# A change to a kernel

A Trainium2 kernel in raw Bass. Each change is traced through the code before it is run; then its result is given, and at the end why.

## The inputs

From the reference program:

~~~python
kernel_name = 'mk_flamingo_gated_d1_seqx_r4_ff72a6'
~~~

The reference program's inputs, by name, type and shape:

~~~text
x: float32 [4, 512, 512]
ctx_1024: float32 [4, 512, 256]
g_xattn: float32 [1]
g_ffn: float32 [1]
L0_xattn_Wq: float32 [128, 256]
L0_xattn_bq: float32 [128]
L0_xattn_Wk: float32 [128, 256]
L0_xattn_bk: float32 [128]
L0_ffn_gate_w: float32 [8, 512]
L0_ffn_router_bias: float32 [8]
L0_ffn_W1: float32 [8, 512, 352]
L0_ffn_W3: float32 [8, 512, 352]
L0_ffn_W2: float32 [8, 352, 512]
L0_ffn_sw1: float32 [704, 512]
L0_ffn_sw3: float32 [704, 512]
L0_ffn_sw2: float32 [512, 704]
~~~

## The kernel

This version passes the check below. Parts that the changes do not touch are left out, as marked.

~~~python
from contextlib import ExitStack
import concourse.bass as bass
from concourse import mybir
P = 128
B, L, D = 4, 512, 512
C, DQ = 256, 128
E, F = 8, 352
KC = D // P
CC = C // P
TB = L // P
TT = B * TB
FCH = [128, 128, 96]
W13, W2C = KC * 2 * F, len(FCH) * D
WC = W13 + W2C
PIECES = [(0, W13 // 2), (W13 // 2, W13 // 2), (W13, W2C)]
PARTS = 8
# ... lines 17 to 22 stand in the diff
X3 W2 A3 U4 V3 M0 X4 M1 W3 U5 V4 M2 X5 R0 R1 M3 W4 T0 T1 U6 V5 X6 W5 G0 G1 R2 R3 U7 V6 X7 T2 T3 W6 V7
W7 G2 G3""".split()
F32, F32R = mybir.dt.float32, mybir.dt.float32r
I32, U32 = mybir.dt.int32, mybir.dt.uint32
# ... lines 27 to 38 stand in the diff
        place = {"at": (nc.sbuf_base + 31) // 32 * 32}
        def sb(name, shape, dt, at=None):
            n = 4
            for s in shape[1:]:
                n *= s
            off = place["at"] if at is None else at
            t = nc.alloc_sbuf_tensor_at(name, shape, dt, offset=off)
            if at is None:
                place["at"] += (n + 31) // 32 * 32
            return t
        acc = sb("acc", [P, TT * D], F32)
# ... lines 50 to 56 left out
        tg = sb("tg", [P, 2], F32)
# ... lines 58 to 70 left out
        rsum = sb("rsum", [P, TB], F32)
        iota_e = sb("iota_e", [P, E], F32)
        iota_t = sb("iota_t", [P, RT + 1], F32)
        iota_k = sb("iota_k", [P, TT], F32)
        below = sb("below", [P, E, E], F32)
# ... lines 76 to 81 stand in the diff
        gT_l = sb("gT_l", [P, 3, P], F32R)
        raw_at = place["at"]
        raw = sb("raw", [P, RAW], F32)
        ring_h_last = place["at"] + 4 * (RING - 1) * WC
        ring_h = sb("ring_h", [P, RING * WC], F32R)
        ring_l_last = place["at"] + 4 * (RING - 1) * WC
        ring_l = sb("ring_l", [P, RING * WC], F32R)
        xTs_h = sb("xTs_h", [P, TB, D], F32R)
        xTs_l = sb("xTs_l", [P, TB, D], F32R)
        arena = place["at"]
        place["at"] = ring_h_last
        ctx_h = sb("ctx_h", [P, CC, L], F32R)
        ctx_l = sb("ctx_l", [P, CC, L], F32R)
        qk_h = sb("qk_h", [P, 2, L], F32R)
        qk_l = sb("qk_l", [P, 2, L], F32R)
        assert place["at"] <= ring_h_last + 4 * WC
        place["at"] = ring_l_last
        lnxT_h = sb("lnxT_h", [P, TB, L], F32R)
        lnxT_l = sb("lnxT_l", [P, TB, L], F32R)
        assert place["at"] <= ring_l_last + 4 * WC
        place["at"] = raw_at + 4 * 2 * PART
        att = sb("att", [P, 2, L], F32)
        wqk_f = att[:, :, :].rearrange("p a b -> p (a b)")[:, 0:CC * 2 * DQ]
        wqk_h = sb("wqk_h", [P, CC, 2 * DQ], F32R)
        wqk_l = sb("wqk_l", [P, CC, 2 * DQ], F32R)
        assert place["at"] <= raw_at + 4 * RAW
        place["at"] = arena
        attT_h = sb("attT_h", [P, TB, L], F32R)
# ... lines 110 to 123 stand in the diff
        idx8 = sb("idx8", [P, TT, 8], U32)
        idxf = sb("idxf", [P, TT, 2], F32)
        one_hot = [sb(f"one_hot{k}", [P, TT, E], F32) for k in range(2)]
        mask = sb("mask", [P, TT * E], F32R)
        ones = sb("ones", [P, P], F32R)
# ... lines 129 to 146 stand in the diff
        bank = [es.enter_context(nc.psum_tensor(f"bank{i}", [P, 512], F32)) for i in range(8)]
        s_const = sem("s_const")
        s_pool_c = sem("s_pool_c")
        s_zero = sem("s_zero")
        s_fill = sem("s_fill")
        s_wqk_h, s_wqk_l = sem("s_wqk_h"), sem("s_wqk_l")
        s_tanh = sem("s_tanh")
        s_x, s_ctx = sem("s_x"), sem("s_ctx")
        s_ctx_h, s_ctx_l = sem("s_ctx_h"), sem("s_ctx_l")
        s_q_ps, s_q_h, s_q_l = sem("s_q_ps"), sem("s_q_h"), sem("s_q_l")
        s_bn1, s_rstd1, s_lnx = sem("s_bn1"), sem("s_rstd1"), sem("s_lnx")
        s_lx_ps, s_lx_h, s_lx_l = sem("s_lx_ps"), sem("s_lx_h"), sem("s_lx_l")
        s_e_ps, s_max, s_exp, s_rsum, s_att = (sem(f"s_{n}") for n in ("e_ps", "max", "exp", "rsum", "att"))
        s_at_ps, s_at_h, s_at_l = sem("s_at_ps"), sem("s_at_h"), sem("s_at_l")
        s_xm_ps, s_x1 = sem("s_xm_ps"), sem("s_x1")
        s_bn2, s_rstd2, s_xn = sem("s_bn2"), sem("s_rstd2"), sem("s_xn")
        s_xn_st = [sem(f"s_xn_st{k}") for k in range(2)]
        s_xt_ps, s_xt_h, s_xt_l = sem("s_xt_ps"), sem("s_xt_h"), sem("s_xt_l")
        s_lg_ps, s_lg = sem("s_lg_ps"), sem("s_lg")
        s_dve, s_pool = sem("s_dve"), sem("s_pool")
        s_score = sem("s_score")
        s_mask, s_rank_ps, s_route, s_slot = sem("s_mask"), sem("s_rank_ps"), sem("s_route"), sem("s_slot")
        s_xd = [sem(f"s_xd{k}") for k in range(4)]
        s_sc = [sem(f"s_sc{k}") for k in range(4)]
        s_wraw = [sem(f"s_wraw{k}") for k in range(3)]
        s_whi = [sem(f"s_whi{k}") for k in range(3)]
        s_wlo, s_shared = sem("s_wlo"), sem("s_shared")
        s_xs = [sem(f"s_xs{k}") for k in range(2)]
        s_xT_ps, s_xT_h, s_xT_l = sem("s_xT_ps"), sem("s_xT_h"), sem("s_xT_l")
        s_h1, s_h3, s_silu, s_g = sem("s_h1"), sem("s_h3"), sem("s_silu"), sem("s_g")
# ... lines 177 to 186 stand in the diff
        b_rank = bank[6:8]
        f = lambda ap: ap.bitcast(F32)
        def wait_alone(eng, semaphore, value):
            value = eng.to_reg(value)
            eng.wait_ge(s_pool_c, 2)
            eng.wait_ge(semaphore, value)
        block = es.enter_context(nc.Block())
        @block.sync
        def _(sp):
            ctx_t = ctxT.rearrange("b (c p) l -> p b c l", p=P)
            def load_ctx(b):
                dst = ctx_f[:, :].rearrange("p (o c l) -> p o c l", o=1, c=CC)
                sp.dma_start(dst, ctx_t[:, bass.ds(b, 1)]).then_inc(s_ctx, 16)
            def load_x(b):
                dst = acc[:, b * TB * D:(b + 1) * TB * D].rearrange("p (t d) -> p t d", t=TB)
# ... lines 202 to 207 stand in the diff
            sp.dma_start(bias_qk[:, :], bqk).then_inc(s_const, 16)
            sp.dma_start(gw_f[:, :].rearrange("p (c n) -> p c n", c=KC), gwT.rearrange("(c p) n -> p c n", p=P)).then_inc(s_const, 16)
            sp.dma_start(rb[:, :], rbias).then_inc(s_const, 16)
            sp.dma_start(gate_in[:, :], gates).then_inc(s_const, 16)
            for b in range(1, B):
                sp.wait_ge(s_x, 16 * b)
                load_x(b)
            def attention_io(b, more):
                if more:
                    sp.wait_ge(s_ctx_l, b + 1)
                    load_ctx(b + 1)
                for t in range(TB):
                    sp.wait_ge(s_xn, b * TB + (t + 1))
# ... lines 221 to 234 stand in the diff
            for t in range(TT):
# ... lines 236 to 272 stand in the diff
            gp.memset(neg_half[:, :], -0.5).then_inc(s_pool_c, 1)
            imprecise = dict(channel_multiplier=0, allow_small_or_imprecise_dtypes=True)
# ... lines 275 to 283 stand in the diff
                    gp.memset(step_r[:, e - 1:e], 1.0 - RING)
            gp.affine_select(out=below[:, :, :], in_=below[:, :, :], compare_op=ALU.is_gt, fill=0.0,
                             base=0, pattern=[[1, E], [-1, E]], channel_multiplier=0)
            gp.affine_select(out=upper_f[:, :], in_=upper_f[:, :], compare_op=ALU.is_gt, fill=0.0,
                             base=0, pattern=[[1, P]], channel_multiplier=-1).then_inc(s_pool_c, 1)
            def context_lo(b):
                pool.wait_ge(s_ctx_h, b + 1)
                gp.tensor_tensor(ctx_l[:, :, :].rearrange("p c l -> p (c l)"), ctx_f[:, :],
                                 f(ctx_h[:, :, :].rearrange("p c l -> p (c l)")), ALU.subtract).then_inc(s_ctx_l, 1)
            def rstd_1(b):
                wait_alone(pool, s_bn1, b + 1)
                gp.tensor_scalar(ve[:, :], mv[:, :, 1], EPS, None, ALU.add).then_inc(s_pool, 1)
                gp.tensor_scalar(mv[:, :, 0], mv[:, :, 0], -1.0, None, ALU.mult).then_inc(s_pool, 1)
                pool.wait_ge(s_pool, b * 9 + 2)
                gp.tensor_tensor(rstd[:, :], ve[:, :], neg_half[:, :], ALU.pow).then_inc(s_pool, 1)
                pool.wait_ge(s_pool, b * 9 + 3)
                gp.tensor_tensor(nb[:, :], mv[:, :, 0], rstd[:, :], ALU.mult).then_inc(s_rstd1, 1)
            def rstd_2(b, t):
                two = slice(t, t + 2)
                wait_alone(pool, s_bn2, b * TB + (t + 2))
                gp.tensor_scalar(ve2[:, two], mv2[:, two, 1], EPS, None, ALU.add).then_inc(s_pool, 1)
                gp.tensor_scalar(mv2[:, two, 0], mv2[:, two, 0], -1.0, None, ALU.mult).then_inc(s_pool, 1)
                pool.wait_ge(s_pool, b * 9 + (5 + 3 * (t // 2)))
                gp.tensor_tensor(rstd2[:, two], ve2[:, two], neg_half[:, two], ALU.pow).then_inc(s_pool, 1)
                pool.wait_ge(s_pool, b * 9 + (6 + 3 * (t // 2)))
                gp.tensor_tensor(nb2[:, two], mv2[:, two, 0], rstd2[:, two], ALU.mult).then_inc(s_rstd2, 1)
            def load_part(i):
                if i >= 2:
                    pool.wait_ge(s_shared, i - 1)
                part = slice(i * PART, (i + 1) * PART)
                pool.dma_start(raw[:, i % 2 * PART:(i % 2 + 1) * PART], wall[:, part]).then_inc(s_wraw[i % 2], 16)
                pool.dma_start(ring_h[:, part], wall[:, part]).then_inc(s_whi[i % 2], 16)
            def split_part(i):
                part = slice(i * PART, (i + 1) * PART)
                pool.wait_ge(s_wraw[i % 2], 16 * (i // 2 + 1))
                pool.wait_ge(s_whi[i % 2], 16 * (i // 2 + 1))
                gp.tensor_tensor(ring_l[:, part], raw[:, i % 2 * PART:(i % 2 + 1) * PART], f(ring_h[:, part]),
                                 ALU.subtract).then_inc(s_shared, 1)
# ... lines 322 to 334 left out
            with pool.Fori(1, B) as b:
                context_lo(b)
                rstd_1(b)
                rstd_2(b, 0)
# ... lines 339 to 387 stand in the diff
            act.wait_ge(s_const, 16 * 5)
            a.activation(wqk_h[:, :, :].rearrange("p c n -> p (c n)"), wqk_f, ACT.Copy).then_inc(s_wqk_h, 1)
            a.activation(gw_h[:, :], gw_f[:, :], ACT.Copy).then_inc(s_wqk_h, 1)
            a.activation(tg[:, :], gate_in[:, :], ACT.Tanh).then_inc(s_tanh, 1)
            def copy_hi(dst, src, ready, count, done):
                act.wait_ge(ready, count)
                a.activation(dst, src, ACT.Copy).then_inc(done, 1)
            def hidden(u):
                act.wait_ge(s_h1, u + 1)
                act.wait_ge(s_g, u + 1)
                a.activation(silu[:, :], b_h1[:, 0:F], ACT.Tanh, scale=0.5).then_inc(s_th, 1)
            def gT_hi(u):
                act.wait_ge(s_gT_ps, u + 1)
                a.activation(gT_h[:, :, :].rearrange("p c n -> p (c n)")[:, 0:2 * P], b_gT[:, 0:2 * P], ACT.Copy)
                a.activation(gT_h[0:FCH[2], 2, :], b_gT[0:FCH[2], 2 * P:3 * P], ACT.Copy).then_inc(s_gT_h, 1)
            def attention(b, shared):
                def tile(t):
                    return acc[:, bass.ds(b * TB * D + t * D, D)]
                def stage_N(t):
# ... lines 407 to 410 left out
                    a.activation(rows[:, t % 2, :], tile(t), ACT.Identity, bias=nb[:, t:t + 1],
                                 scale=rstd[:, t:t + 1]).then_inc(s_lnx, 1)
# ... lines 413 to 415 left out
                def stage_L(t):
                    copy_hi(lnxT_h[:, :, t * P:(t + 1) * P], b_of[f"L{t}"][:, :].rearrange("p (c l) -> p c l", c=TB),
# ... lines 418 to 422 left out
                def stage_D(t):
                    act.wait_ge(s_rsum, b * TB + (t + 1))
                    a.activation(att[:, t % 2, :], att[:, t % 2, :], ACT.Copy, scale=rsum[:, t:t + 1]).then_inc(s_att, 1)
# ... lines 426 to 428 left out
                def stage_R(t):
# ... lines 430 to 433 left out
                    a.activation(rows[:, t % 2, :], tile(t), ACT.Identity, bias=nb2[:, t:t + 1],
                                 scale=rstd2[:, t:t + 1]).then_inc(s_xn, 1)
# ... lines 436 to 442 left out
                a.activation(ctx_h[:, :, :].rearrange("p c l -> p (c l)"), ctx_f[:, :], ACT.Copy).then_inc(s_ctx_h, 1)
# ... lines 444 to 446 left out
            act.sem_inc(s_g, 1)
            act.sem_inc(s_ycp, 2)
            attention(0, False)
            with act.Fori(1, B) as b:
                attention(b, True)
            act.wait_ge(s_lg, B)
            act.wait_ge(s_xn_st[0], 16 + 16 * TT // 2)
            act.wait_ge(s_xn_st[1], 16 + 16 * TT // 2)
            act.wait_ge(s_fill, 16)
            a.activation(score[:, :, :].rearrange("p t e -> p (t e)"), logits[:, :], ACT.Sigmoid).then_inc(s_score, 1)
            u0 = 8 * (B - 1)
# ... lines 458 to 465 left out
            def xT_hi(n):
                act.wait_ge(s_xT_ps, n + 1)
                a.activation(xT_h[:, :, :].rearrange("p c n -> p (c n)"), b_xT[:, :], ACT.Copy).then_inc(s_xT_h, 1)
# ... lines 469 to 471 left out
            xT_hi(1)
            def routed(t, k, j, nxt, turn):
                if nxt:
                    hidden_silu(t + (2 * TT + 1))
# ... lines 476 to 489 stand in the diff
            chain = {"n": 0}
            def link(ins, base=0):
                chain["n"] += 1
                ins.then_inc(s_dve, 1)
                if isinstance(base, int):
                    dve.wait_ge(s_dve, base + chain["n"])
                else:
                    wait_alone(dve, s_dve, base + chain["n"])
            dve.wait_ge(s_wqk_h, 2)
            v.tensor_tensor(wqk_l[:, :, :].rearrange("p c n -> p (c n)"), wqk_f,
                            f(wqk_h[:, :, :].rearrange("p c n -> p (c n)")), ALU.subtract).then_inc(s_wqk_l, 1)
            v.tensor_tensor(gw_l[:, :], gw_f[:, :], f(gw_h[:, :]), ALU.subtract).then_inc(s_wqk_l, 1)
            dve.wait_ge(s_tanh, 1)
            per_b = 1 + TB
            def half(u):
                dve.wait_ge(s_th, u + 1)
                v.scalar_tensor_tensor(out=silu[:, :], in0=silu[:, :], scalar=1.0, in1=b_h1[:, 0:F],
                                       op0=ALU.add, op1=ALU.mult).then_inc(s_silu, 1)
            def shared_product(u):
                dve.wait_ge(s_silu, u + 2)
                dve.wait_ge(s_h3, u + 1)
                v.scalar_tensor_tensor(out=g[:, :], in0=silu[:, :], scalar=0.5, in1=b_h3[:, 0:F],
                                       op0=ALU.mult, op1=ALU.mult).then_inc(s_g, 1)
            def gT_lo(u):
                dve.wait_ge(s_gT_h, u + 1)
                v.tensor_tensor(gT_l[:, :, :].rearrange("p c n -> p (c n)")[:, 0:2 * P], b_gT[:, 0:2 * P],
                                f(gT_h[:, :, :].rearrange("p c n -> p (c n)")[:, 0:2 * P]), ALU.subtract)
                v.tensor_tensor(gT_l[0:FCH[2], 2, :], b_gT[0:FCH[2], 2 * P:3 * P], f(gT_h[0:FCH[2], 2, :]),
                                ALU.subtract).then_inc(s_gT_l, 1)
            def add_shared(n):
                tile = acc[:, bass.ds(n * D, D)]
                dve.wait_ge(s_y, n + 1)
                v.scalar_tensor_tensor(out=tile, in0=b_y[0][:, :], scalar=tg[:, 1:2], in1=tile,
                                       op0=ALU.mult, op1=ALU.add).then_inc(s_yacc, 1)
            def copy_logits(b):
                dve.wait_ge(s_lg_ps, b + 1)
                v.tensor_copy(logits[:, bass.ds(b * TB * E, TB * E)], b_of["G"][:, 0:TB * E]).then_inc(s_lg, 1)
            def sub_hi(dst, src, hi, ready, count, done):
                dve.wait_ge(ready, count)
                v.tensor_tensor(dst, src, f(hi), ALU.subtract).then_inc(done, 1)
            def attention(b, shared):
# ... lines 531 to 536 left out
                def stage_Q(k):
                    dve.wait_ge(s_q_h, b * 2 + (k + 1))
                    v.scalar_tensor_tensor(out=qk_l[:, k, :], in0=b_of[f"Q{k}"][:, :], scalar=bias_qk[:, k:k + 1],
                                           in1=f(qk_h[:, k, :]), op0=ALU.add, op1=ALU.subtract).then_inc(s_q_l, 1)
# ... lines 541 to 543 left out
                def stage_E(t):
                    dve.wait_ge(s_e_ps, b * TB + (t + 1))
                    v.tensor_reduce(nmax[:, t:t + 1], b_of[f"E{t}"][:, :], AX, ALU.max, negate=True).then_inc(s_max, 1)
# ... lines 547 to 552 left out
                def stage_M(t):
                    dve.wait_ge(s_xm_ps, b * TB + (t + 1))
                    v.scalar_tensor_tensor(out=tile(t), in0=b_of[f"M{t}"][:, :], scalar=tg[:, 0:1], in1=tile(t),
                                           op0=ALU.mult, op1=ALU.add).then_inc(s_x1, 1)
# ... lines 557 to 578 left out
            dve.sem_inc(s_silu, 1)
            dve.sem_inc(s_yacc, 1)
            attention(0, False)
            with dve.Fori(1, B) as b:
                attention(b, True)
            copy_logits(B - 1)
            u0 = 8 * (B - 1)
            half(u0)
            base = B * per_b
            chain["n"] = 0
            def over(ap, n):
                return ap.rearrange("p (o k) -> p o k", o=1).broadcast_to([P, n, ap.shape[1]])
            dve.wait_ge(s_score, 1)
            dve.wait_ge(s_pool_c, 7)
            link(v.tensor_tensor(sel[:, :, :], score[:, :, :], over(rb[:, :], TT), ALU.add), base)
            for t in range(TT):
                o = v.max(top8[:, t, :], sel[:, t, :])
            link(o, base)
            for t in range(TT):
                o = v.max_index(idx8[:, t, :], top8[:, t, :], sel[:, t, :])
            link(o, base)
            link(v.tensor_copy(idxf[:, :, :], idx8[:, :, 0:2]), base)
            ie = over(iota_e[:, :], TT)
            for k in range(2):
                o = v.tensor_tensor(one_hot[k][:, :, :], ie, idxf[:, :, k:k + 1].broadcast_to([P, TT, E]), ALU.is_equal)
            link(o, base)
            v.tensor_copy(upper[:, :], upper_f[:, :])
            v.memset(f(ones[:, :]), 1.0)
            v.tensor_tensor(mask[:, :].rearrange("p (t e) -> p t e", t=TT), one_hot[0][:, :, :], one_hot[1][:, :, :], ALU.add).then_inc(s_mask, 1)
            shared_product(u0)
            def shared_step(q):
                half(u0 + q)
                gT_lo(u0 + q - 1)
                shared_product(u0 + q)
# ... lines 613 to 627 stand in the diff
            link(v.tensor_copy(pre[0][:, :, :].rearrange("p t e -> p (t e)"), b_rank[1][:, 0:TT * E]), base)
            s, k = 1, 0
            while s < TT:
                v.tensor_copy(pre[1 - k][:, 0:s, :], pre[k][:, 0:s, :])
                link(v.tensor_tensor(pre[1 - k][:, s:, :], pre[k][:, s:, :], pre[k][:, 0:TT - s, :], ALU.add), base)
                s, k = 2 * s, 1 - k
            incl = pre[k]
            total = incl[:, TT - 1:TT, :].rearrange("p o e -> p e o")
# ... lines 636 to 641 stand in the diff
            link(v.tensor_scalar(first_r[:, :], first[:, :], float(P), None, ALU.mult), base)
            link(v.tensor_tensor(cnt[:, :, :], incl[:, :, :], cnt[:, :, :], ALU.subtract), base)
            link(v.tensor_tensor(cnt[:, :, :], cnt[:, :, :], over(first_r[:, :], TT), ALU.add), base)
            link(v.tensor_tensor(cnt[:, :, :].rearrange("p t e -> p (t e)"), b_rank[0][:, 0:TT * E],
                                 cnt[:, :, :].rearrange("p t e -> p (t e)"), ALU.add), base)
            for k in range(2):
                link(v.tensor_tensor(tmp[:, :, :], one_hot[k][:, :, :], cnt[:, :, :], ALU.mult), base)
                link(v.tensor_reduce(slot_f[:, :], tmp[:, :, :], AX, ALU.add), base)
                link(v.tensor_copy(slot[:, k, :], slot_f[:, :]), base)
            dve.sem_inc(s_slot, 1)
            shared_step(3)
            fe = over(first[:, 1:E], RT + 1)
            link(v.tensor_tensor(passed[:, :, :], iota_t[:, :].rearrange("p (t o) -> p t o", o=1).broadcast_to([P, RT + 1, E - 1]), fe, ALU.is_ge), base)
            link(v.tensor_reduce(tile_f[:, 1, :], passed[:, :, :], AX, ALU.add), base)
# ... lines 656 to 667 stand in the diff
            def xT_lo(n):
                dve.wait_ge(s_xT_h, n + 1)
                v.tensor_tensor(xT_l[:, :, :].rearrange("p c n -> p (c n)"), b_xT[:, :],
                                f(xT_h[:, :, :].rearrange("p c n -> p (c n)")), ALU.subtract).then_inc(s_xT_l, 1)
            def product(u):
                dve.wait_ge(s_silu, u + 2)
                dve.wait_ge(s_h3, u + 1)
                v.tensor_tensor(g[:, :], silu[:, :], b_h3[:, 0:F], ALU.mult).then_inc(s_g, 1)
# ... lines 676 to 680 left out
            def routed(t, nxt, turn):
                gT_lo(t + 2 * TT)
                if nxt:
                    product(t + (2 * TT + 1))
                if turn:
                    xT_lo(t + 2)
            with dve.Fori(0, (RT - 2) // 2) as j:
                for k in range(2):
# ... lines 689 to 704 stand in the diff
            def product3(out, pairs):
                n = 0
                for sh, sl, mh, ml in pairs:
                    for s, m in ((sh, mh), (sh, ml), (sl, mh)):
# ... lines 709 to 715 left out
            def up(which, r, xh, xl):
                pairs = []
                for c in range(KC):
                    lo = c * 2 * F + which * F
                    pairs.append((xh[:, c * P:(c + 1) * P], xl[:, c * P:(c + 1) * P],
                                  ring_h[:, bass.ds(r + lo, F)], ring_l[:, bass.ds(r + lo, F)]))
# ... lines 722 to 727 left out
            def down(u, r, k, start, stop):
                pe.wait_ge(s_gT_l, u + 1)
                n, last = 0, 3 * len(FCH) - 1
                for c, w in enumerate(FCH):
                    lo = W13 + c * D
                    mh, ml = ring_h[0:w, bass.ds(r + lo, D)], ring_l[0:w, bass.ds(r + lo, D)]
                    for s, m in ((gT_h[0:w, c, :], mh), (gT_h[0:w, c, :], ml), (gT_l[0:w, c, :], mh)):
                        o = t_.matmul(b_y[k][:, :], s, m, start=(start and n == 0), stop=(stop and n == last))
                        n += 1
                return o
            def shared_up(u, q, which):
                if which == 0:
                    pe.wait_ge(s_silu, u + 1)
                up(which, q % 2 * WC, xTs_h[:, q // 2, :], xTs_l[:, q // 2, :])
            def shared_down(u, q, n):
                if q % 2 == 0:
                    pe.wait_ge(s_yacc, n + 1)
                o = down(u, q % 2 * WC, 0, q % 2 == 0, q % 2 == 1)
                if q % 2:
                    o.then_inc(s_y, 1)
            def attention(b, shared):
# ... lines 749 to 794 left out
                stages = {"Q": stage_Q, "L": stage_L, "E": stage_E, "A": stage_A, "M": stage_M, "T": stage_T, "G": stage_G}
# ... lines 796 to 806 left out
            with pe.Fori(1, B) as b:
                attention(b, True)
            u0 = 8 * (B - 1)
# ... lines 810 to 819 left out
                shared_down(u0 + q - 1, q - 1, TT - TB + (q - 1) // 2)
            def turn_x(k, landed):
                pe.wait_ge(s_xs[k], landed)
                for c in range(KC):
# ... lines 824 to 831 stand in the diff
            pe.wait_ge(s_wlo, w)
            up(0, r, xh, xl)
            turn_g(2 * TT - 1)
            up(1, r, xh, xl)
            turn_x(1, 16)
            shared_down(2 * TT - 1, 7, TT - 1)
# ... lines 838 to 845 stand in the diff
                    up(0, r, xh, xl)
                turn_g(t + 2 * TT)
                if nxt:
# ... lines 849 to 855 stand in the diff
                for k in range(2):
                    routed(j * 2 + k, k, j, True, True)
            for t in range((RT - 2) // 2 * 2, RT):
                routed(t, t % 2, t // 2, t + 1 < RT, t + 2 < RT)
def kernel(**inputs):
    import numpy as np
    import concourse.bacc as bacc
    from concourse.bass_utils import run_bass_kernel_spmd as run
    a = {k: np.asarray(v) for k, v in inputs.items()}
    def expert(w1, w3, w2):
        up = np.concatenate([w1.reshape(KC, P, F), w3.reshape(KC, P, F)], axis=2).transpose(1, 0, 2)
        pad = np.concatenate([w2, np.zeros((len(FCH) * P - F, D), w2.dtype)])
        return np.concatenate([up.reshape(P, W13), pad.reshape(len(FCH), P, D).transpose(1, 0, 2).reshape(P, W2C)], axis=1)
    sw1, sw3, sw2 = (a["L0_ffn_" + n].T for n in ("sw1", "sw3", "sw2"))
    parts = [expert(sw1[:, s:s + F], sw3[:, s:s + F], sw2[s:s + F]) for s in (0, F)]
    parts += [expert(a["L0_ffn_W1"][e], a["L0_ffn_W3"][e], a["L0_ffn_W2"][e]) for e in range(E)]
    arrays = {
        "x": a["x"],
        "ctxT": a["ctx_1024"].transpose(0, 2, 1),
        "wqk": np.concatenate([a["L0_xattn_Wq"], a["L0_xattn_Wk"]]).T,
        "bqk": np.stack([a["L0_xattn_bq"], a["L0_xattn_bk"]], axis=1),
        "gwT": a["L0_ffn_gate_w"].T,
        "rbias": np.broadcast_to(a["L0_ffn_router_bias"], (P, E)),
        "gates": np.broadcast_to(np.concatenate([a["g_xattn"], a["g_ffn"]]), (P, 2)),
        "wall": np.concatenate(parts, axis=1),
    }
# ... lines 882 to 890 stand in the diff
~~~

## The check

Each version is built for the chip and then run in the instruction-level simulator with its race detector on. The run must end, and the outputs must be finite and agree with the reference within bounds. A version can fail by a data race, a semaphore race, a deadlock, NaN or inf, wrong values, a read of memory that it has not written, or a refusal by the build. The simulator fills memory that was never written with NaN and refuses most reads of bytes that still belong to an earlier tile.

## Change 1, to the kernel above

~~~diff
--- before.py
+++ after.py
@@ -17,6 +17,8 @@
 PART = 2 * WC // PARTS
 RAW = 3 * W2C
 RING = 3
+TAG = 1 + E
+XW = D + TAG
 RT = (2 * TT * P + E * (P - 1)) // P
 EPS = 1e-5
 ORDER = """N0 N1 Q0 Q1 U0 L0 L1 X0 E0 U1 V0 E1 D0 X1 N2 D1 A0 W0 L2 U2 V1 E2 A1 X2 N3 D2 W1 L3 E3 U3 V2 A2 D3
@@ -27,12 +29,11 @@
 ALU = mybir.AluOpType
 ACT = mybir.ActivationFunctionType
 AX = mybir.AxisListType.X
-def flamingo_kernel(nc, x, ctxT, wqk, bqk, gwT, rbias, gates, wall, out, xn_dram, xs_dram, ys_dram):
+def flamingo_kernel(nc, x, ctxT, wqk, bqk, gwT, rbias, gates, wall, out, xn_dram, xs_dram):
     x_t = x.rearrange("b (t p) d -> p b t d", p=P)
-    out_t = out.rearrange("b (t p) d -> (b t) p d", p=P)
+    out_b = out[0:TT * P].rearrange("(b t p) d -> p b t d", p=P, t=TB)
     xn_t = xn_dram.rearrange("(t p) d -> t p d", p=P)
     xs_t = xs_dram.rearrange("(t p) d -> t p d", p=P)
-    ys_t = ys_dram.rearrange("(t p) d -> t p d", p=P)
     with ExitStack() as es:
         def sem(name):
             return es.enter_context(nc.semaphore(name))
@@ -76,6 +77,8 @@
         step_r = sb("step_r", [P, E], F32)
         upper_f = sb("upper_f", [P, P], F32)
         upper = sb("upper", [P, P], F32R)
+        tags = sb("tags", [P, TT, TAG], F32)
+        tag = sb("tag", [P, 4, TAG], F32)
         silu = sb("silu", [P, F], F32)
         g = sb("g", [P, F], F32)
         gT_h = sb("gT_h", [P, 3, P], F32R)
@@ -110,14 +113,14 @@
         attT_l = sb("attT_l", [P, TB, L], F32R)
         ctx_f = sb("ctx_f", [P, CC * L], F32)
         rows = sb("rows", [P, 2, D], F32)
-        zero = sb("zero", [P, D], F32)
+        blank = sb("blank", [P, XW], F32)
         assert place["at"] <= 229376, place["at"]
         place["at"] = arena
         xs = sb("xs", [P, 2, D], F32)
         xT_h = sb("xT_h", [P, KC, P], F32R)
         xT_l = sb("xT_l", [P, KC, P], F32R)
         xd_at = place["at"]
-        xd = sb("xd", [P, 4, D], F32)
+        xd = sb("xd", [P, 4, XW], F32)
         score = sb("score", [P, TT, E], F32)
         sel = sb("sel", [P, TT, E], F32)
         top8 = sb("top8", [P, TT, 8], F32)
@@ -129,18 +132,16 @@
         tmp = sb("tmp", [P, TT, E], F32)
         cnt = sb("cnt", [P, TT, E], F32)
         pre = [sb(f"pre{k}", [P, TT, E], F32) for k in range(2)]
-        picked = sb("picked", [P, 2, TT], F32)
         wsum = sb("wsum", [P, TT], F32)
-        weight = sb("weight", [P, 2, TT], F32)
         ntile = sb("ntile", [P, E], F32)
         first = sb("first", [P, E], F32)
         first_r = sb("first_r", [P, E], F32)
         slot_f = sb("slot_f", [P, TT], F32)
         slot = sb("slot", [P, 2, TT], U32)
         passed = sb("passed", [P, RT + 1, E - 1], F32)
-        tile_f = sb("tile_f", [P, 2, RT + 1], F32)
-        tile_tab = sb("tile_tab", [P, 2, RT + 1], I32)
-        free_tab = sb("free_tab", [P, E], I32)
+        tile_f = sb("tile_f", [P, 4, RT + 1], F32)
+        tile_tab = sb("tile_tab", [P, 5, RT + 1], I32)
+        IN_RING, SPLIT, LOAD, RAW_NEXT, COLUMN = range(5)
         assert place["at"] <= 229376, place["at"]
         place["at"] = xd_at
         ysb = sb("ysb", [P, 2, D], F32)
@@ -177,10 +178,9 @@
         s_th = sem("s_th")
         s_gT_ps, s_gT_h, s_gT_l = sem("s_gT_ps"), sem("s_gT_h"), sem("s_gT_l")
         s_y, s_yacc, s_ycp = sem("s_y"), sem("s_yacc"), sem("s_ycp")
-        s_yst = [sem(f"s_yst{k}") for k in range(2)]
-        s_gy = [sem(f"s_gy{k}") for k in range(8)]
-        s_comb = sem("s_comb")
-        s_out = sem("s_out")
+        s_tag = sem("s_tag")
+        s_tag_in = [sem(f"s_tag_in{k}") for k in range(4)]
+        s_out, s_added = sem("s_out"), sem("s_added")
         b_h1, b_h3, b_gT, b_y, b_xT = bank[0], bank[1], bank[2], bank[3:5], bank[5]
         b_of = {n: bank[4 + k] for k, names in enumerate((
             "Q0 E0 E2 A2 M2 T2", "Q1 E1 A1 A3 M3 T3", "L0 A0 L3 M0 T0 G", "L1 L2 E3 M1 T1")) for n in names.split()}
@@ -202,6 +202,10 @@
                 sp.dma_start(dst, x_t[:, b]).then_inc(s_x, 16)
             for k in range(2):
                 sp.sem_inc(s_xn_st[k], 16)
+            def store_x2(b):
+                sp.wait_ge(s_yacc, b * TB + (TB + 1))
+                sp.dma_start(out_b[:, bass.ds(b, 1)],
+                             acc[:, bass.ds(b * TB * D, TB * D)].rearrange("p (o t d) -> p o t d", o=1, t=TB)).then_inc(s_out, 16)
             load_ctx(0)
             sp.dma_start(wqk_f.rearrange("p (c n) -> p c n", c=CC), wqk.rearrange("(c p) n -> p c n", p=P)).then_inc(s_const, 16)
             load_x(0)
@@ -221,14 +225,19 @@
                     sp.dma_start(xn_t[bass.ds(b * TB + t, 1)].rearrange("o p d -> p o d"),
                                  rows[:, t % 2:t % 2 + 1, :]).then_inc(s_xn_st[t % 2], 16)
             attention_io(0, True)
-            sp.wait_ge(s_zero, 1)
+            sp.wait_ge(s_zero, 2)
             sp.dma_start(xs_dram.rearrange("(t p) d -> p t d", p=P),
-                         zero[:, :].rearrange("p (o d) -> p o d", o=1).broadcast_to([P, RT, D])).then_inc(s_fill, 16)
-            with sp.Fori(1, B - 1) as b:
+                         blank[:, :].rearrange("p (o d) -> p o d", o=1).broadcast_to([P, RT, XW])).then_inc(s_fill, 16)
+            attention_io(1, True)
+            with sp.Fori(2, B - 1) as b:
                 attention_io(b, True)
+                store_x2(b - 2)
             attention_io(B - 1, False)
+            store_x2(B - 3)
             def load_xs(t, k):
-                sp.dma_start(xs[:, k:k + 1, :], xs_t[bass.ds(t, 1)].rearrange("o p d -> p o d")).then_inc(s_xs[k], 16)
+                sp.dma_start(xs[:, k:k + 1, :], xs_t[bass.ds(t, 1), :, 0:D].rearrange("o p d -> p o d")).then_inc(s_xs[k], 16)
+            def load_tag(t, k):
+                sp.dma_start(tag[:, k:k + 1, :], xs_t[bass.ds(t, 1), :, D:XW].rearrange("o p d -> p o d")).then_inc(s_tag_in[k], 16)
             sp.wait_ge(s_xm_ps, TT)
             for k in range(2):
                 sp.wait_ge(s_xn_st[k], 16 + 16 * TT // 2)
@@ -236,37 +245,36 @@
                 k = t % 4
                 if t >= 4:
                     sp.wait_ge(s_sc[k], 32 * (t // 4))
-                sp.dma_start(xd[:, k, :], xn_t[t]).then_inc(s_xd[k], 16)
+                sp.dma_start(xd[:, k, 0:D], xn_t[t]).then_inc(s_xd[k], 16)
             for k in range(4):
                 sp.wait_ge(s_sc[k], 2 * 16 * TT // 4)
-            for t in range(4):
-                if t >= 2:
-                    sp.wait_ge(s_xT_ps, t - 1)
+            for t in range(2):
+                load_xs(t, t)
+                load_tag(t, t)
+            store_x2(B - 2)
+            for t in range(2, 4):
+                sp.wait_ge(s_xT_ps, t - 1)
                 load_xs(t, t % 2)
-            def store_y(t, k):
-                sp.wait_ge(s_ycp, t + 3)
-                sp.dma_start(ys_t[bass.ds(t, 1)].rearrange("o p d -> p o d"), ysb[:, k:k + 1, :]).then_inc(s_yst[k], 16)
-            with sp.Fori(0, (RT - 5) // 2) as j:
-                for k in range(2):
-                    sp.wait_ge(s_xT_ps, j * 2 + (k + 3))
-                    load_xs(j * 2 + (k + 4), k)
-                    store_y(j * 2 + k, k)
-            for t in range((RT - 5) // 2 * 2, RT):
-                if t + 4 < RT:
-                    sp.wait_ge(s_xT_ps, t + 3)
-                    load_xs(t + 4, t % 2)
-                store_y(t, t % 2)
-            for t in range(TT):
-                sp.wait_ge(s_comb, t + 1)
-                sp.dma_start(out_t[t], acc[:, t * D:(t + 1) * D]).then_inc(s_out, 16)
-            sp.wait_ge(s_out, 16 * TT)
+            store_x2(B - 1)
+            def ahead(t, k):
+                sp.wait_ge(s_xT_ps, t + 3)
+                load_xs(t + 4, k % 2)
+                sp.wait_ge(s_added, t * 16 + 16)
+                load_tag(t + 2, (k + 2) % 4)
+            with sp.Fori(0, (RT - 4) // 4) as j:
+                for k in range(4):
+                    ahead(j * 4 + k, k)
+            for t in range((RT - 4) // 4 * 4, RT - 4):
+                ahead(t, t % 4)
+            for t in range(RT - 4, RT - 2):
+                sp.wait_ge(s_added, t * 16 + 16)
+                load_tag(t + 2, (t + 2) % 4)
+            sp.wait_ge(s_added, 16 * RT + 32)
         @block.gpsimd
         def _(pool):
             gp = nc.gpsimd
-            for k in range(2):
-                pool.sem_inc(s_yst[k], 16)
             gp.memset(ident[:, :], 0.0).then_inc(s_pool_c, 1)
-            gp.memset(zero[:, :], 0.0).then_inc(s_zero, 1)
+            gp.memset(blank[:, :], 0.0).then_inc(s_zero, 1)
             pool.wait_ge(s_pool_c, 1)
             gp.affine_select(out=ident[:, :], in_=ident[:, :], compare_op=ALU.not_equal, fill=1.0,
                              base=0, pattern=[[-1, P]], channel_multiplier=1).then_inc(s_pool_c, 1)
@@ -275,9 +283,15 @@
             gp.iota(iota_e[:, :], pattern=[[1, E]], base=0, **imprecise)
             gp.iota(iota_t[:, :], pattern=[[1, RT + 1]], base=0, **imprecise)
             gp.iota(iota_k[:, :], pattern=[[P, TT]], base=0, **imprecise)
+            gp.iota(tags[:, :, 0].bitcast(I32), pattern=[[P, TT]], base=0, channel_multiplier=1)
             gp.memset(below[:, :, :], 1.0).then_inc(s_pool_c, 1)
             gp.memset(step_r[:, :], 1.0).then_inc(s_pool_c, 1)
             gp.memset(upper_f[:, :], 1.0).then_inc(s_pool_c, 1)
+            pool.wait_ge(s_zero, 1)
+            gp.iota(blank[:, D:D + 1].bitcast(I32), pattern=[[0, 1]], base=TT * P, channel_multiplier=1).then_inc(s_zero, 1)
+            for k in range(2):
+                half_k = slice(k * P // 2, (k + 1) * P // 2)
+                pool.dma_start(out[TT * P + k * P // 2:TT * P + (k + 1) * P // 2], blank[half_k, 0:D]).then_inc(s_added, 16)
             pool.wait_ge(s_pool_c, 6)
             for e in range(1, E):
                 if (e + 2) % RING == 0:
@@ -339,49 +353,59 @@
                 rstd_2(b, 2)
             def load_raw(e, n):
                 lo, w = PIECES[n]
-                pool.dma_start(raw[:, n * W2C:n * W2C + w], wall[:, bass.ds(e * WC + lo, w)]).then_inc(s_wraw[n], 16)
+                pool.dma_start(raw[:, n * W2C:n * W2C + w], wall[:, bass.ds(e * WC + (2 * WC + lo), w)]).then_inc(s_wraw[n], 16)
             pool.wait_ge(s_xm_ps, TT)
             for n in range(3):
-                load_raw(2, n)
+                load_raw(0, n)
             landed = [16 * PARTS // 2, 16 * PARTS // 2, 0]
-            def split_weights(e, r, k, more):
+            def split_weights(e, at, following):
                 for n, (lo, w) in enumerate(PIECES):
-                    pool.dma_start(ring_h[:, bass.ds(r * WC + lo, w)], wall[:, bass.ds(e * WC + lo, w)]).then_inc(s_whi[n], 16)
+                    pool.dma_start(ring_h[:, bass.ds(at + lo, w)], wall[:, bass.ds(e * WC + (2 * WC + lo), w)]).then_inc(s_whi[n], 16)
                 for n, (lo, w) in enumerate(PIECES):
-                    pool.wait_ge(s_wraw[n], k * 16 + (landed[n] + 16))
-                    pool.wait_ge(s_whi[n], k * 16 + (landed[n] + 16))
-                    part = bass.ds(r * WC + lo, w)
+                    wait_alone(pool, s_wraw[n], e * 16 + (landed[n] + 16))
+                    wait_alone(pool, s_whi[n], e * 16 + (landed[n] + 16))
+                    part = bass.ds(at + lo, w)
                     gp.tensor_tensor(ring_l[:, part], raw[:, n * W2C:n * W2C + w], f(ring_h[:, part]),
                                      ALU.subtract).then_inc(s_wlo, 1)
-                    if more:
-                        pool.wait_ge(s_wlo, k * 3 + (n + 1))
-                        load_raw(e + 1, n)
-            split_weights(2, 2, 0, True)
+                    wait_alone(pool, s_wlo, e * 3 + (n + 1))
+                    load_raw(following, n)
+            split_weights(0, 2 * WC, 1)
             pool.wait_ge(s_fill, 16)
             pool.wait_ge(s_slot, 1)
             for t in range(TT):
                 pool.wait_ge(s_xd[t % 4], 16 * (t // 4 + 1))
+                gp.tensor_copy(xd[:, t % 4, D:XW], tags[:, t, :]).then_inc(s_tag, 1)
+                pool.wait_ge(s_tag, t + 1)
                 for k in range(2):
                     pool.indirect_dma_start(xs_dram, bass.IndirectOffsetOnAxis(slot[:, k, t:t + 1], 0),
                                             xd[:, t % 4, :], None).then_inc(s_sc[t % 4], 16)
             pool.wait_ge(s_y, TT)
-            split_weights(3, 0, 1, True)
-            split_weights(4, 1, 2, True)
+            split_weights(1, 0, 2)
+            split_weights(2, WC, 3)
             pool.wait_ge(s_route, 1)
-            for e in range(5, E + 2):
-                freed = pool.value_load(free_tab[0:1, e - 2:e - 1], min_val=1, max_val=TT + RT)
-                wait_alone(pool, s_y, freed)
-                split_weights(e, e % RING, e - 2, e < E + 1)
-            pool.wait_ge(s_wlo, 3 * E)
-            pool.wait_ge(s_yst[0], 16 + 16 * ((RT + 1) // 2))
-            pool.wait_ge(s_yst[1], 16 + 16 * (RT // 2))
-            for t in range(TT):
-                if t >= 4:
-                    pool.wait_ge(s_comb, t - 3)
-                for k in range(2):
-                    q = 2 * (t % 4) + k
-                    pool.indirect_dma_start(raw[:, q * D:(q + 1) * D], None, ys_dram,
-                                            bass.IndirectOffsetOnAxis(slot[:, k, t:t + 1], 0)).then_inc(s_gy[q], 16)
+            pool.wait_ge(s_out, 16 * B)
+            def add_tile(t, k):
+                wait_alone(pool, s_ycp, t + 3)
+                wait_alone(pool, s_added, t * 16 + 32)
+                pool.indirect_dma_start(out, bass.IndirectOffsetOnAxis(tag[:, k, 0:1].bitcast(U32), 0),
+                                        ysb[:, k % 2, :], None, compute_op=ALU.add).then_inc(s_added, 16)
+            def next_weights(t):
+                e = pool.value_load(tile_tab[0:1, LOAD, bass.ds(t, 1)], min_val=0, max_val=E - 1)
+                with pool.If(e > 0):
+                    e = pool.value_load(tile_tab[0:1, LOAD, bass.ds(t, 1)], min_val=RING, max_val=E - 1)
+                    at = pool.value_load(tile_tab[0:1, IN_RING, bass.ds(t, 1)], min_val=0, max_val=(RING - 1) * WC)
+                    following = pool.value_load(tile_tab[0:1, RAW_NEXT, bass.ds(t, 1)], min_val=1, max_val=E - 1)
+                    split_weights(e, at, following)
+            with pool.Fori(0, RT // 4) as j:
+                for k in range(4):
+                    add_tile(j * 4 + k, k)
+                    next_weights(j * 4 + k)
+            for t in range(RT // 4 * 4, RT):
+                add_tile(t, t % 4)
+                if t < RT - 1:
+                    next_weights(t)
+            for n in range(3):
+                pool.wait_ge(s_wraw[n], landed[n] + 16 * (E + 1))
         @block.scalar
         def _(act):
             a = nc.scalar
@@ -476,14 +500,18 @@
                 gT_hi(t + 2 * TT)
                 if turn:
                     xT_hi(t + 2)
-                act.wait_ge(s_y, t + (TT + 1))
-                act.wait_ge(s_yst[k], j * 16 + 16)
-                a.activation(ysb[:, k, :], b_y[k][:, :], ACT.Copy).then_inc(s_ycp, 1)
-            with act.Fori(0, (RT - 2) // 2) as j:
-                for k in range(2):
-                    routed(j * 2 + k, k, j, True, True)
-            for t in range((RT - 2) // 2 * 2, RT):
-                routed(t, t % 2, t // 2, t + 1 < RT, t + 2 < RT)
+                column = act.value_load(tile_tab[0:1, COLUMN, bass.ds(t, 1)], min_val=1, max_val=E)
+                wait_alone(act, s_y, t + (TT + 1))
+                wait_alone(act, s_tag_in[k], j * 16 + 16)
+                wait_alone(act, s_added, t * 16 + 16)
+                a.activation(ysb[:, k % 2, :], b_y[k % 2][:, :], ACT.Copy,
+                             scale=tag[:, k, bass.ds(column, 1)]).then_inc(s_ycp, 1)
+            act.wait_ge(s_route, 1)
+            with act.Fori(0, (RT - 2) // 4) as j:
+                for k in range(4):
+                    routed(j * 4 + k, k, j, True, True)
+            for t in range((RT - 2) // 4 * 4, RT):
+                routed(t, t % 4, t // 4, t + 1 < RT, t + 2 < RT)
         @block.vector
         def _(dve):
             v = nc.vector
@@ -613,15 +641,14 @@
                 if q % 2 == 0:
                     add_shared(TT - TB + q // 2 - 1)
             shared_step(1)
-            for k in range(2):
-                link(v.tensor_tensor(tmp[:, :, :], one_hot[k][:, :, :], score[:, :, :], ALU.mult), base)
-                link(v.tensor_reduce(picked[:, k, :], tmp[:, :, :], AX, ALU.add), base)
-            link(v.tensor_tensor(wsum[:, :], picked[:, 0, :], picked[:, 1, :], ALU.add), base)
+            weighted = tags[:, :, 1:TAG]
+            link(v.tensor_tensor(tmp[:, :, :], one_hot[0][:, :, :], one_hot[1][:, :, :], ALU.add), base)
+            link(v.tensor_tensor(weighted, tmp[:, :, :], score[:, :, :], ALU.mult), base)
+            link(v.tensor_reduce(wsum[:, :], weighted, AX, ALU.add), base)
             link(v.tensor_scalar(wsum[:, :], wsum[:, :], 1e-12, None, ALU.max), base)
             link(v.reciprocal(wsum[:, :], wsum[:, :]), base)
-            for k in range(2):
-                link(v.tensor_tensor(picked[:, k, :], picked[:, k, :], wsum[:, :], ALU.mult), base)
-                link(v.tensor_scalar(weight[:, k, :], picked[:, k, :], tg[:, 1:2], None, ALU.mult), base)
+            link(v.tensor_tensor(weighted, weighted, wsum[:, :].rearrange("p (t o) -> p t o", o=1).broadcast_to([P, TT, E]), ALU.mult), base)
+            link(v.tensor_scalar(weighted, weighted, tg[:, 1:2], None, ALU.mult), base)
             shared_step(2)
             dve.wait_ge(s_rank_ps, 1)
             v.tensor_copy(cnt[:, :, :].rearrange("p t e -> p (t e)"), b_rank[1][:, 0:TT * E])
@@ -636,6 +663,7 @@
             cmp = tmp[:, :, :].rearrange("p t e -> p (t e)").rearrange("p (e t) -> p e t", e=E)
             link(v.tensor_tensor(cmp, total.broadcast_to([P, E, TT]), over(iota_k[:, :], E), ALU.is_gt), base)
             link(v.tensor_reduce(ntile[:, :], cmp, AX, ALU.add), base)
+            link(v.tensor_scalar(ntile[:, :], ntile[:, :], 1.0, None, ALU.max), base)
             less = tmp[:, 0:E, :]
             link(v.tensor_tensor(less, below[:, :, :], over(ntile[:, :], E), ALU.mult), base)
             link(v.tensor_reduce(first[:, :], less, AX, ALU.add), base)
@@ -656,12 +684,19 @@
             link(v.tensor_tensor(passed[:, :, :], passed[:, :, :],
                                  over(step_r[:, 0:E - 1], RT + 1), ALU.mult), base)
             link(v.tensor_reduce(tile_f[:, 0, :], passed[:, :, :], AX, ALU.add), base)
+            expert = tile_f[:, 1, :]
             link(v.tensor_scalar(tile_f[:, 0, :], tile_f[:, 0, :], float(WC), 2.0 * WC, ALU.mult, ALU.add), base)
-            link(v.tensor_scalar(tile_f[:, 1, :], tile_f[:, 1, :], 3.0, 3.0, ALU.mult, ALU.add), base)
-            link(v.tensor_copy(tile_tab[:, :, :], tile_f[:, :, :]), base)
-            link(v.tensor_scalar(first_r[:, :], first[:, :], float(TT), None, ALU.add), base)
-            v.tensor_copy(free_tab[:, 2:E], first_r[:, 0:E - 2])
-            link(v.tensor_copy(free_tab[:, 0:2], first_r[:, 0:2]), base)
+            v.tensor_copy(tile_tab[:, IN_RING, :], tile_f[:, 0, :])
+            v.tensor_scalar(tile_tab[:, SPLIT, :], expert, 3.0, 3.0, ALU.mult, ALU.add)
+            v.tensor_scalar(tile_tab[:, COLUMN, :], expert, 1.0, None, ALU.add)
+            v.memset(tile_f[:, 2:4, RT:RT + 1], 0.0)
+            v.tensor_tensor(tile_f[:, 2, 0:RT], tile_f[:, 1, 1:RT + 1], tile_f[:, 1, 0:RT], ALU.subtract)
+            link(v.tensor_scalar(tile_f[:, 3, 0:RT], tile_f[:, 1, 0:RT], float(RING), None, ALU.add), base)
+            link(v.tensor_tensor(tile_f[:, 2, :], tile_f[:, 2, :], tile_f[:, 3, :], ALU.mult), base)
+            link(v.tensor_scalar(tile_f[:, 3, :], tile_f[:, 2, :], float(E), None, ALU.is_lt), base)
+            link(v.tensor_tensor(tile_f[:, 2, :], tile_f[:, 2, :], tile_f[:, 3, :], ALU.mult), base)
+            v.tensor_copy(tile_tab[:, LOAD, :], tile_f[:, 2, :])
+            link(v.tensor_scalar(tile_tab[:, RAW_NEXT, :], tile_f[:, 2, :], 1.0, float(E - 1), ALU.add, ALU.min), base)
             dve.sem_inc(s_route, 1)
             for q in range(4, 8):
                 shared_step(q)
@@ -689,16 +724,6 @@
                     routed(j * 2 + k, True, True)
             for t in range((RT - 2) // 2 * 2, RT):
                 routed(t, t + 1 < RT, t + 2 < RT)
-            for t in range(TT):
-                tile = acc[:, t * D:(t + 1) * D]
-                for k in range(2):
-                    q = 2 * (t % 4) + k
-                    dve.wait_ge(s_gy[q], 16 * (t // 4 + 1))
-                    o = v.scalar_tensor_tensor(out=tile, in0=raw[:, q * D:(q + 1) * D], scalar=weight[:, k, t:t + 1], in1=tile,
-                                               op0=ALU.mult, op1=ALU.add)
-                    if k == 0:
-                        link(o, base)
-                o.then_inc(s_comb, 1)
         @block.tensor
         def _(pe):
             t_ = nc.tensor
@@ -824,8 +849,8 @@
                     o = t_.transpose(b_xT[:, c * P:(c + 1) * P], xs[:, k, c * P:(c + 1) * P], ident[:, :])
                 o.then_inc(s_xT_ps, 1)
             turn_x(0, 16)
-            r = pe.value_load(tile_tab[0:1, 0, 0:1], min_val=0, max_val=(RING - 1) * WC)
-            w = pe.value_load(tile_tab[0:1, 1, 0:1], min_val=3, max_val=3 * E)
+            r = pe.value_load(tile_tab[0:1, IN_RING, 0:1], min_val=0, max_val=(RING - 1) * WC)
+            w = pe.value_load(tile_tab[0:1, SPLIT, 0:1], min_val=3, max_val=3 * E)
             xh, xl = (x[:, :, :].rearrange("p c n -> p (c n)") for x in (xT_h, xT_l))
             pe.wait_ge(s_xT_l, 1)
             pe.wait_ge(s_silu, 2 * TT + 1)
@@ -838,8 +863,8 @@
             pe.wait_ge(s_yacc, TT + 1)
             def routed(t, k, j, nxt, turn):
                 if nxt:
-                    r = pe.value_load(tile_tab[0:1, 0, bass.ds(t + 1, 1)], min_val=0, max_val=(RING - 1) * WC)
-                    w = pe.value_load(tile_tab[0:1, 1, bass.ds(t + 1, 1)], min_val=3, max_val=3 * E)
+                    r = pe.value_load(tile_tab[0:1, IN_RING, bass.ds(t + 1, 1)], min_val=0, max_val=(RING - 1) * WC)
+                    w = pe.value_load(tile_tab[0:1, SPLIT, bass.ds(t + 1, 1)], min_val=3, max_val=3 * E)
                     pe.wait_ge(s_xT_l, t + 2)
                     pe.wait_ge(s_silu, t + (2 * TT + 2))
                     pe.wait_ge(s_wlo, w)
@@ -849,7 +874,7 @@
                     up(1, r, xh, xl)
                 if turn:
                     turn_x(k, j * 16 + 32)
-                r0 = pe.value_load(tile_tab[0:1, 0, bass.ds(t, 1)], min_val=0, max_val=(RING - 1) * WC)
+                r0 = pe.value_load(tile_tab[0:1, IN_RING, bass.ds(t, 1)], min_val=0, max_val=(RING - 1) * WC)
                 pe.wait_ge(s_ycp, t + 1)
                 down(t + 2 * TT, r0, k, True, True).then_inc(s_y, 1)
             with pe.Fori(0, (RT - 2) // 2) as j:
@@ -882,9 +907,8 @@
     arrays = {k: np.ascontiguousarray(v) for k, v in arrays.items()}
     nc = bacc.Bacc("TRN2", target_bir_lowering=False, num_devices=1)
     args = [nc.dram_tensor(k, v.shape, mybir.dt.from_np(v.dtype), kind="ExternalInput").ap() for k, v in arrays.items()]
-    args.append(nc.dram_tensor("out", (B, L, D), F32, kind="ExternalOutput").ap())
+    args.append(nc.dram_tensor("out", (TT * P + P, D), F32, kind="ExternalOutput").ap())
     args.append(nc.dram_tensor("xn_dram", (TT * P, D), F32, kind="Internal").ap())
-    args.append(nc.dram_tensor("xs_dram", (RT * P, D), F32, kind="Internal").ap())
-    args.append(nc.dram_tensor("ys_dram", (RT * P, D), F32, kind="Internal").ap())
+    args.append(nc.dram_tensor("xs_dram", (RT * P, XW), F32, kind="Internal").ap())
     flamingo_kernel(nc, *args)
-    return run(nc, [arrays], core_ids=[0]).results[0]["out"]
+    return run(nc, [arrays], core_ids=[0]).results[0]["out"][:TT * P].reshape(B, L, D)
~~~

### Trace

1. The diff in order.
- Constants: `TAG` = 9, `XW` = 521. `ys_dram` is gone; `out` becomes [2176, 512] with 128 spare rows, and `xs_dram` rows widen to 521.
- SBUF: `tags`, `tag` and `blank` (for `zero`) are added, `xd` is wider, `tile_f` has 4 rows and `tile_tab` 5. `picked`, `weight` and `free_tab` go.
- Semaphores: `s_yst`, `s_gy`, `s_comb` go; `s_tag`, `s_tag_in[4]`, `s_added` arrive.
- SP: `store_x2`, `load_tag`, `ahead`. Pool: tag iota, two pad DMAs into `out`, tag copy before the scatter, `add_tile`, `next_weights`.
- ACT: routed copy scaled by a tag column, unrolled by 4. DVE: weights into `tags`, new tables, combine loop removed. PE: table rows renamed.

2. Are there enough tiles now that `ntile` is at least 1? RT = (4096 + 1016)//128 = 39. With m empty experts the bound is 32 + (1016 + m)/128; m ≤ 7 gives at most 39.99, so 39 tiles suffice.

3. Tags. `tags[:, :, 0]` gets 128t + p as int bits, and DVE writes columns 1..8 as masked score/sum times gate. Pool copies after `pool.wait_ge(s_slot, 1)`, which follows the linked DVE writes. Column = expert + 1 selects the right weight. A blank row has index 2048 + p and weights 0, its x is 0, and it adds 0 to a spare row. Within one tile a token occurs once (its two experts differ) and blanks differ by p, so no index repeats in one accumulating DMA. The Trainium skill's DMA page requires that.

4. `blank`: memset increments `s_zero` to 1, Pool waits 1, iota increments it to 2. The pad DMAs read columns 0:512, written by the memset; SP waits 2 before filling `xs_dram`. No unwritten byte is read. For `xd`, SP writes 0:D, Pool writes D:XW after `s_xd` and waits `s_tag` ≥ t+1; slot reuse at t = 4 needs `s_sc` ≥ 32, the full count of both scatters.

5. DVE tables. Each reader of `tile_f` follows a linked result or a later linked instruction. LOAD is (expert(t+1) − expert(t))·(expert(t)+3), zero if not below 8; the RT entry is memset to 0. Every expert has a tile, so steps are 0 or 1. LOAD is 3..7 once each, in order. RAW_NEXT is 4,5,6,7,7. Raw loads: 1 initial + 8 splits = 9, matching the final wait `16 * (E + 1)`.

6. Can the ring be overwritten while read? Expert 3 goes to expert 0's slot (2·WC) after `add_tile(last tile of 0)`, which waited `s_ycp` t+3. That copy waited `s_y` t+17, the end of `down(t)`. The next `up` uses expert 1's slot. The removed `freed` wait is replaced by this chain.

7. Deadlock? `store_x2(0)` in trip b = 2 needs `s_yacc` ≥ 5, tiles 0..3; later stores need 9, 13, 17. The last comes after `load_xs(3)`, so PE's second `turn_x` has its input already. Most attention bodies are left out, but `u0 = 8 * (B - 1)` and `add_shared(TT - TB + ...)` place earlier tiles before. Pool's `s_out` ≥ 64 depends on those four stores only. In the loop, `ahead(t)` waits for add t−2, which needs no input later than xs t+4. Pool's splits wait only on DMAs and its own earlier work. No cycle appears.

8. Loop ends. `ahead` runs t = 0..34 (32 in trips, 3 in the tail), loading xs 4..38 and tags 2..36; the next loop loads tags 37 and 38. ACT runs 36 in trips and 36..38 in the tail; slot t%4 waits 16(t//4)+16 on `s_tag_in`. `ysb[k % 2]` and `b_y[k % 2]` match PE's parity. `ysb` lies over `xd`, whose scatters completed before `load_xs(0)`.

9. `s_added`. The pads raise it to 32; add t raises it to 48 + 16t. `add_tile(t)` waits 16t + 32, so one add is in flight: t = 0 waits 32, t = 19 waits 336, t = 38 waits 640, and SP ends at 656. ACT's `wait_alone(act, s_added, t * 16 + 16)` is meant as "add t−2 landed": t = 2 waits 48, add 0; t = 1 waits 32, both pads.

10. What does t = 0 wait for? It waits 16. The two pads are issued back to back, `for k in range(2): ... .then_inc(s_added, 16)`, with nothing between. Either pad, or a mix of both, can supply 16. The DMA page of the Trainium skill states that two DMAs in flight on one semaphore let a threshold be met by the other's engine completions, and that the same queue does not order completion.

11. Does another wait close it first? Pool's first wait for 32 is in `add_tile(0)`, after `s_ycp` ≥ 3, which needs ACT's t = 0 copy itself. So that wait does not put ACT's wait for 16 behind both pads. SP's `ahead(0)` also waits `s_added` ≥ 16. No printed wait for 32 on `s_added` comes before either. Neither wait protects data at t = 0: `ysb` slot 0 and tag slot 2 are free. Values are therefore unharmed.

12. Comparison of habits: `load_part` uses `s_wraw[i % 2]` and `s_whi[i % 2]` for two Pool DMAs in flight, `s_const` is waited at all five, and `s_sc` at full pairs. The pads' partial threshold differs from all of these.

13. Legality: add in a DMA is issued from Pool, as required. ACT's scale is a [P, 1] pointer operand at a register offset. SBUF growth is under 1 KiB.

14. Weighing: data ordering, indices and counts hold. The one place that matches a fault is the wait for 16 on `s_added` with two unordered increments of 16. A semaphore race is the forecast, with a pass as the main alternative if the detector accepts two Pool DMAs as ordered.

Verdict before the run: it fails with a semaphore race (chance of passing: 45 in 100).

### Result

The version passed the check.

## Why change 1 passed

A near version was refused by the build:

~~~text
negative_wait: it waits on a semaphore against a negative constant, or a register that may be negative, for which a chip waits for ever: leave such a wait out: ['Pool_tmp_1078', 'Pool_tmp_1094', 'Pool_tmp_1103', 'Pool_tmp_1112', 'Pool_tmp_1236', 'Pool_tmp_1252', 'Pool_tmp_1261', 'Pool_tmp_1270', 'Pool_tmp_1392', 'Pool_tmp_1408', 'Pool_tmp_1417', 'Pool_tmp_14
~~~

From that version to this one (the hunks that bear on the fault; one other is left out):

~~~diff
--- before.py
+++ after.py
@@ -354,21 +354,21 @@
             def load_raw(e, n):
                 lo, w = PIECES[n]
-                pool.dma_start(raw[:, n * W2C:n * W2C + w], wall[:, bass.ds(e * WC + lo, w)]).then_inc(s_wraw[n], 16)
+                pool.dma_start(raw[:, n * W2C:n * W2C + w], wall[:, bass.ds(e * WC + (2 * WC + lo), w)]).then_inc(s_wraw[n], 16)
             pool.wait_ge(s_xm_ps, TT)
             for n in range(3):
-                load_raw(2, n)
+                load_raw(0, n)
             landed = [16 * PARTS // 2, 16 * PARTS // 2, 0]
             def split_weights(e, at, following):
                 for n, (lo, w) in enumerate(PIECES):
-                    pool.dma_start(ring_h[:, bass.ds(at + lo, w)], wall[:, bass.ds(e * WC + lo, w)]).then_inc(s_whi[n], 16)
+                    pool.dma_start(ring_h[:, bass.ds(at + lo, w)], wall[:, bass.ds(e * WC + (2 * WC + lo), w)]).then_inc(s_whi[n], 16)
                 for n, (lo, w) in enumerate(PIECES):
-                    wait_alone(pool, s_wraw[n], e * 16 + (landed[n] - 16))
-                    wait_alone(pool, s_whi[n], e * 16 + (landed[n] - 16))
+                    wait_alone(pool, s_wraw[n], e * 16 + (landed[n] + 16))
+                    wait_alone(pool, s_whi[n], e * 16 + (landed[n] + 16))
                     part = bass.ds(at + lo, w)
                     gp.tensor_tensor(ring_l[:, part], raw[:, n * W2C:n * W2C + w], f(ring_h[:, part]),
                                      ALU.subtract).then_inc(s_wlo, 1)
-                    wait_alone(pool, s_wlo, e * 3 + (n - 5))
+                    wait_alone(pool, s_wlo, e * 3 + (n + 1))
                     load_raw(following, n)
-            split_weights(2, 2 * WC, 3)
+            split_weights(0, 2 * WC, 1)
             pool.wait_ge(s_fill, 16)
             pool.wait_ge(s_slot, 1)
@@ -381,6 +381,6 @@
                                             xd[:, t % 4, :], None).then_inc(s_sc[t % 4], 16)
             pool.wait_ge(s_y, TT)
-            split_weights(3, 0, 4)
-            split_weights(4, WC, 5)
+            split_weights(1, 0, 2)
+            split_weights(2, WC, 3)
             pool.wait_ge(s_route, 1)
             pool.wait_ge(s_out, 16 * B)
@@ -391,9 +391,9 @@
                                         ysb[:, k % 2, :], None, compute_op=ALU.add).then_inc(s_added, 16)
             def next_weights(t):
-                e = pool.value_load(tile_tab[0:1, LOAD, bass.ds(t, 1)], min_val=0, max_val=E + 1)
+                e = pool.value_load(tile_tab[0:1, LOAD, bass.ds(t, 1)], min_val=0, max_val=E - 1)
                 with pool.If(e > 0):
-                    e = pool.value_load(tile_tab[0:1, LOAD, bass.ds(t, 1)], min_val=RING + 2, max_val=E + 1)
+                    e = pool.value_load(tile_tab[0:1, LOAD, bass.ds(t, 1)], min_val=RING, max_val=E - 1)
                     at = pool.value_load(tile_tab[0:1, IN_RING, bass.ds(t, 1)], min_val=0, max_val=(RING - 1) * WC)
-                    following = pool.value_load(tile_tab[0:1, RAW_NEXT, bass.ds(t, 1)], min_val=1, max_val=E + 1)
+                    following = pool.value_load(tile_tab[0:1, RAW_NEXT, bass.ds(t, 1)], min_val=1, max_val=E - 1)
                     split_weights(e, at, following)
             with pool.Fori(0, RT // 4) as j:
~~~

The easiest place to break was the wait arithmetic in `split_weights`. Change 1 makes it run on an expert number loaded into a register under `pool.If(e > 0)`. Experts are now counted from 0, so every offset added is positive: `landed[n] + 16` gives 80, 80 and 16, and `n + 1` gives 1, 2 and 3. Then `e * 16 + (landed[n] + 16)` and `e * 3 + (n + 1)` cannot fall below zero.

The near version counted the wall's blocks, from 2, and subtracted: `landed[n] - 16` is -16 for n = 2, and `n - 5` is -5, -4 and -3. Its values were positive where used: `split_weights(2, 2 * WC, 3)` waits for 16 and 1, and with `min_val=RING + 2` the least e is 5, giving 64 and 10. The build still refused "a register that may be negative", so it likely does not carry the `min_val` bound through the subtraction. The names come four to a group; likely these are the three `s_wlo` values and one shared -16 value for `s_wraw[2]` and `s_whi[2]`.

The rule comes from the message. The block offset moved to the address, `e * WC + (2 * WC + lo)`, so the same bytes load.

The trace in hindsight. Step 14 and the verdict went wrong. The forecast turned `wait_alone(act, s_added, t * 16 + 16)`, with two pad increments of 16, into a semaphore race. That the detector reports this was assumed; the run reported nothing.

Step 11 itself showed that at t = 0 the wait guards no data. At t = 1 it asks for 32, both pads in full, and Pool waits for 32 before the first add, so later thresholds are exact. The skill's warning about a shared semaphore concerns two DMAs still in flight; here `split_part` had waited for later Pool DMAs in full, and by the DMA page each of the 16 engines posts its +1 only after its earlier writes, so both pads had landed before either wait for 16. The detector's rule for two DMAs of one queue is not printed. How the chip behaves is not run.

No step visited the constants in `wait_alone(pool, s_wraw[n], e * 16 + (landed[n] + 16))` and `wait_alone(pool, s_wlo, e * 3 + (n + 1))`, now computed from a loaded register. Step 6 followed ring reuse and step 5 the tables, but neither checked the sign of those sums. The other counts recomputed here, RT = 39, nine raw loads and 656, hold.

To carry over. When a change makes a wait value depend on a loaded register, check that the expression cannot look negative to the build, even if the real values are positive. Before calling a shared threshold a semaphore race, check whether earlier waits already prove the increments landed, and if not, whether each increment that the wait did not count is ordered after the wait or after the increments that it counted.
